# A change to a kernel

A Trainium2 kernel in raw Bass. Each change is traced through the code before it is run; then its result is given, and at the end why.

## The inputs

From the reference program:

~~~python
kernel_name = 'mk_decoder_preln_d1_seqx_r4_d7d0c3'
~~~

The reference program's inputs, by name, type and shape:

~~~text
x: float32 [16, 256, 256]
ctx_1024: float32 [16, 256, 256]
L0_attn_Wq: float32 [256, 256]
L0_attn_Wk: float32 [256, 256]
L0_attn_Wv: float32 [256, 256]
L0_attn_Wo: float32 [256, 256]
L0_attn_omega: float32 [128, 64]
L0_attn_W1: float32 [256, 1024]
L0_attn_b1: float32 [1024]
L0_attn_W2: float32 [1024, 256]
L0_attn_b2: float32 [256]
L0_attn_gamma: float32 [256]
L0_attn_beta: float32 [256]
L0_xattn_edge_index: int32 [2, 16]
L0_xattn_Wq: float32 [256, 256]
L0_xattn_bq: float32 [256]
L0_xattn_Wk: float32 [256, 256]
L0_xattn_bk: float32 [256]
L0_xattn_Wv: float32 [256, 256]
L0_xattn_bv: float32 [256]
L0_ffn_Wg: float32 [16, 256]
L0_ffn_W1: float32 [16, 256, 176]
L0_ffn_W2: float32 [16, 176, 256]
L0_ffn_W3: float32 [16, 256, 176]
~~~

## The kernel

This version passes the check below. Parts that the changes do not touch are left out, as marked.

~~~python
from contextlib import ExitStack
import concourse.bass as bass
from concourse import mybir
F32 = mybir.dt.float32
F32R = mybir.dt.float32r
I32 = mybir.dt.int32
BF16 = mybir.dt.bfloat16
ALU = mybir.AluOpType
ACT = mybir.ActivationFunctionType
AX_X = mybir.AxisListType.X
P = 128
LN_EPS = 1e-5
ATTN_LN_EPS = 1e6
FEAT_EPS = 1e-6
def decoder(nc, x, ctxT, WqT, WkT, Wv, Wo, omegaT, W1, b1, W2, b2, gamma, beta,
            xWqT, xbq, xWkT, xbk, xWvT, xbv, WgT, E1, E3, E2, out):
    NSEQ, S, D = x.shape
    DC = D // P
    TS = S // P
    NT = NSEQ * TS
# ... lines 21 to 24 left out
    NE = WgT.shape[1]
# ... lines 26 to 28 left out
    TOPK = 2
    SLOT_TILES = NT * TOPK + NE
    NASSIGN = NT * P * TOPK
    SCORE_SCALE = float(D) ** -0.5
    PHI_SCALE = float(M) ** -0.5
    PROJ_SCALE = float(DH) ** -0.25
# ... lines 35 to 37 left out
    assert SLOT_TILES <= P and SLOT_TILES % 16 == 0 and IR <= LO and LO + IR <= P
    RW = D + 16
    EXPERT_ROWS = NT * P
    ROW_TILES = NE * NT + 1
    row_dram = nc.dram_tensor("expert_rows", (ROW_TILES * P, RW), F32, kind="Internal").ap()
    row_tiles = row_dram.rearrange("(t p) w -> p t w", p=P)
    row_bands = row_dram[0:NE * EXPERT_ROWS, :].rearrange("(e k p q) w -> p k e (q w)", e=NE, k=NSEQ, p=P)
    sum_dram = nc.dram_tensor("row_sums", (NT * P + SLOT_TILES * P, D), F32, kind="Internal").ap()
    x_v = x.rearrange("b (t p) d -> p (b t) d", p=P)
    ctx_v = ctxT.rearrange("b (c p) s -> p b c s", p=P)
    GB = 8
    ADDING = 3
    DUMP = SLOT_TILES * P
    sum_v = sum_dram[DUMP:DUMP + NT * P, :].rearrange("(t p) d -> p t d", p=P)
    COPIES = 16
    sum_parts = sum_dram[DUMP:DUMP + NT * P, :].rearrange("(n p q) d -> n p (q d)", n=COPIES, p=P)
    out_parts = out.rearrange("b s d -> (b s) d").rearrange("(n p q) d -> n p (q d)", n=COPIES, p=P)
    with ExitStack() as stack:
        def sb(name, shape, dt=F32):
            return stack.enter_context(nc.sbuf_tensor(name, shape, dt))
        def sem(name):
            return stack.enter_context(nc.semaphore(name))
        X = sb("X", [P, NT, D])
        wg_sb = sb("wg_sb", [P, DC, NE])
# ... lines 62 to 70 left out
        ident = sb("ident", [P, P])
        mask = sb("mask", [P, ATW])
        before = sb("before", [P, P])
# ... lines 74 to 79 left out
        back = sb("back", [P, TS, NE])
        part_no = sb("part_no", [P, 1])
        place0 = sb("place0", [P, NE])
        row_no = sb("row_no", [P, NT])
        rows = sb("rows", [P, TS, TOPK, RW])
        zero_rows = sb("zero_rows", [P, TS * RW])
        dump_no = sb("dump_no", [P, SLOT_TILES])
        logits, eq, masked, upto = (sb(n, [P, TS, NE]) for n in ("logits", "eq", "masked", "upto"))
        oh = sb("oh", [P, TS, NE], BF16)
        hot = sb("hot", [P, TOPK, TS, NE])
        best, pick = sb("best", [P, TOPK, TS]), sb("pick", [P, TOPK, TS])
        counts = sb("counts", [P, 2 * TS, NE])
        carry = sb("carry", [P, TS, NE])
        sums = sb("sums", [P, TOPK, TS, NE])
        place_i = sb("place_i", [P, 2, TOPK, TS], I32)
# ... lines 95 to 104 left out
        rsum = sb("rsum", [P, TS])
        gap, egap, gden = (sb(n, [P, TS]) for n in ("gap", "egap", "gden"))
        need_i, need_s = sb("need_i", [P, NE], I32), sb("need_s", [P, NE], I32)
        total, need, cum_a, cum_b, ended, ended_need = (sb(n, [P, NE]) for n in (
            "total", "need", "cum_a", "cum_b", "ended", "ended_need"))
        expert_of_tile, first_tile, row_f, row_g = (sb(n, [P, 1]) for n in (
            "expert_of_tile", "first_tile", "row_f", "row_g"))
        silu_first = sb("silu_first", [P, 1])
# ... lines 113 to 121 stand in the diff
        def pair(name, n):
            return tuple(sb1(f"{name}_{part}", [P, n], F32R)[:, :] for part in ("hi", "lo"))
        def cut(tiles, pattern, **sizes):
            return tuple(t.rearrange(pattern, **sizes) for t in tiles)
        wq, wk = (cut(pair(n, DC * H * M), "p (c n) -> p c n", c=DC) for n in ("wq", "wk"))
        wv, wo = (cut(pair(n, DC * D), "p (c n) -> p c n", c=DC) for n in ("wv", "wo"))
        phi = sb1("phi", [P, 4, H, M])
        qpT = sb1("qpT", [P, H, S])
# ... lines 130 to 132 left out
        assert DC * NE * 2 * INTER <= attn_cols
# ... lines 134 to 157 left out
        assert TS * TOPK * RW <= 4 * S + TS * H * V1W
        rows_last = relu_v1[:, 0:TS * TOPK * RW].rearrange("p (t j w) -> p t j w", t=TS, j=TOPK)
        aT = phi[:, :, :, :].rearrange("p g h m -> p (g h m)")[:, 0:H * ATW].rearrange("p (h s) -> p h s", h=H)
        early_scope.close()
        QE = NE // 4
        e13_sb = sb("e13_sb", [P, DC, NE, 2 * INTER])
        assert attn_cols == DC * NE * 2 * INTER + QE * D
        e2_tmp_a = sb("e2_tmp_a", [P, QE, D], F32R)
        e2a = tuple(sb(f"e2a_{part}", [P, NE, D], F32R)[:, :, :] for part in ("hi", "lo"))
        e2b = sb("e2b", [P, NE, D], F32R)[:, :, :]
        e2_tmp = (e2_tmp_a, sb("e2_tmp_b", [P, QE, D], F32R))
        assert freed_cols == attn_cols + 3 * NE * D + QE * D
        narrow = sb("narrow", [P, 17 * 512])
        place = [0]
        def carve(n):
            place[0] += n
# ... lines 174 to 179 stand in the diff
        hid = carve(2 * 2 * P).rearrange("p (u i) -> p u i", u=2)
        hidT = tuple(sb(f"hidT_{part}", [P, 2, 2, P], F32R)[:, :, :, :] for part in ("hi", "lo"))
        sidx = sb("sidx", [P, GB], I32)
        ps = stack.enter_context(nc.psum_tensor("ps", [P, 8, 512], F32))
        fuse_loaded, attn_loaded, ffn_loaded, cross_loaded = (sem(n) for n in (
            "fuse_loaded", "attn_loaded", "ffn_loaded", "cross_loaded"))
        em_loaded, e2_loaded = sem("em_loaded"), sem("e2_loaded")
# ... lines 187 to 220 left out
        xn3T_ps, xn3T_ready = sem("xn3T_ps"), sem("xn3T_ready")
        logit_ps, logit_ready = sem("logit_ps"), sem("logit_ready")
        chosen, gated = sem("chosen"), sem("gated")
        ranked = sem("ranked")
        routed = sem("routed")
        (zeros_ready, zeroed, oh_ready, rank_ps, counts_ready, hot_used, place_ready, placed,
         gap_ready, egap_ready, row_ready, expert_ps, plan_ready) = (sem(n) for n in (
# ... lines 228 to 233 stand in the diff
            "xgT_ps", "xgT_ready", "e13_ps", "silu_ready", "hid_ready"))
        hidT_ps, hidT_hi, hidT_ready, e2_ps, yg_ready = (sem(n) for n in (
            "hidT_ps", "hidT_hi_ready", "hidT_ready", "e2_ps", "yg_ready"))
        x2_stored, gates_ready, may_add, out_stored = (sem(n) for n in (
            "x2_stored", "gates_ready", "may_add", "out_stored"))
        held = sem("held")
        N_CONST = 19
# ... lines 241 to 243 left out
        def hold(eng, s, value):
            eng.wait_ge(s, value)
            eng.sem_inc(held)
        def in_turns(eng, turn):
            for i in range(3):
                turn(i, i, i - 1 if i >= 1 else None, i - 2 if i >= 2 else None, None, i + 1)
            with eng.Fori(3, NSEQ - 1) as i:
                turn(i, i, i - 1, i - 2, i - 3, i + 1)
            turn(NSEQ - 1, NSEQ - 1, NSEQ - 2, NSEQ - 3, NSEQ - 4, None)
            turn(NSEQ, None, NSEQ - 1, NSEQ - 2, NSEQ - 3, None)
            turn(NSEQ + 1, None, None, NSEQ - 1, NSEQ - 2, None)
            turn(NSEQ + 2, None, None, None, NSEQ - 1, None)
        def in_groups(step, eng, begin=None):
            for u in range(GB):
                step(u, u, False)
            with eng.Fori(0, (SLOT_TILES // GB - 2) // 2) as g:
# ... lines 260 to 265 left out
            for u in range(GB):
                step(SLOT_TILES - GB + u, u, True)
        def first(n):
            return isinstance(n, int) and n == 0
        def tiles_of(seq):
            return bass.ds(seq * TS, TS)
        block = stack.enter_context(nc.Block())
        @block.sync
        def _(sp):
            def load(dst, src, s):
                sp.dma_start(dst, src).then_inc(s, 16)
            def load_x(n):
                if not first(n):
                    sp.wait_ge(x_loaded, n * 16)
                sp.dma_start(X[:, tiles_of(n), :], x_v[:, tiles_of(n), :]).then_inc(x_loaded, 16)
# ... lines 281 to 301 left out
            sp.wait_ge(zeros_ready, 1)
            sp.dma_start(row_tiles[:, ROW_TILES - 1, :], zero_rows[:, 0:RW]).then_inc(zeroed, 16)
            def clear_band(k):
                hold(sp, zeroed, (k + 1) * 16)
                sp.dma_start(row_bands[:, bass.ds(k, 1), :, :].rearrange("p k e w -> p (k e) w"),
                             zero_rows[:, :].unsqueeze(1).broadcast_to([P, NE, TS * RW])).then_inc(zeroed, 16)
            def load_experts_up():
                sp.wait_ge(wo_ps, NSEQ)
# ... lines 310 to 313 left out
            def load_experts_down():
                sp.wait_ge(w2_ps, NSEQ)
                load(e2a[1].bitcast(F32), E2[:, 0:P, :].rearrange("e p d -> p e d"), e2_loaded)
                sp.wait_ge(e2b_zero, 1)
                for lo in (0, LO):
                    load(e2b[lo:lo + IR].bitcast(F32), E2[:, P:INTER, :].rearrange("e p d -> p e d"), e2_loaded)
            def turn(i, a, f, b, r, nxt):
                last_ffn = isinstance(i, int) and i == NSEQ
# ... lines 322 to 327 left out
                if b is not None:
                    if not (isinstance(b, int) and b == NSEQ - 1):
                        sp.wait_ge(ctx_ready, b + 1)
                        sp.dma_start(ctx_raw, ctx_v[:, bass.ds(b + 1, 1), :, :]
                                     .rearrange("p b c s -> p (b c) s")).then_inc(ctx_loaded, 16)
                    if last_ffn:
                        load_experts_down()
                    sp.wait_ge(x2_ready, b + 1)
# ... lines 336 to 352 stand in the diff
            for u in range(GB):
# ... lines 354 to 361 stand in the diff
            pool.memset(ones[:, :], 1.0).then_inc(blank, 1)
            pool.memset(halfneg[:, :], -0.5).then_inc(const_ready, 1)
            pool.memset(eps_ln[:, :], LN_EPS).then_inc(const_ready, 1)
            pool.memset(eps_attn[:, :], ATTN_LN_EPS).then_inc(const_ready, 1)
            pool.memset(feat_eps[:, :], FEAT_EPS).then_inc(const_ready, 1)
            pool.memset(v1[:, :, :, DH:V1W], 1.0).then_inc(const_ready, 1)
            pool.memset(mask[:, :], 1.0).then_inc(blank, 1)
            pool.wait_ge(blank, 2)
            pool.affine_select(out=ident[:, :], in_=ones[:, :], compare_op=ALU.is_equal, fill=0.0, base=0,
# ... lines 371 to 373 left out
            for lo in (0, S):
                pool.affine_select(out=mask[:, lo:lo + P], in_=mask[:, lo:lo + P], compare_op=ALU.is_ge, fill=0.0,
                                   base=0, pattern=[[1, P]], channel_multiplier=-1).then_inc(const_ready, 1)
            fl = {"allow_small_or_imprecise_dtypes": True}
            pool.iota(back[:, :, :], pattern=[[0, TS], [-1, NE]], base=NE, channel_multiplier=0, **fl)\
                .then_inc(const_ready, 1)
            pool.iota(part_no[:, :], pattern=[[1, 1]], base=0, channel_multiplier=1, **fl).then_inc(const_ready, 1)
            for c in (place0[:, :], carry[:, 0, :]):
                pool.iota(c, pattern=[[NT * P, NE]], base=0, channel_multiplier=0, **fl).then_inc(const_ready, 1)
            pool.iota(row_no[:, :], pattern=[[P, NT]], base=DUMP, channel_multiplier=1, **fl).then_inc(const_ready, 1)
            pool.iota(dump_no[:, :], pattern=[[P, SLOT_TILES]], base=0, channel_multiplier=1, **fl)\
                .then_inc(const_ready, 1)
            pool.iota(round_of[:, :].rearrange("p (g u) -> p g u", u=GB), pattern=[[16, SLOT_TILES // GB], [0, GB]],
                      base=16, channel_multiplier=0, **fl).then_inc(const_ready, 1)
            pool.memset(zero_rows[:, :], 0.0).then_inc(zeros_ready, 1)
            pool.memset(rows[:, :, :, D + 2:RW], 0.0).then_inc(const_ready, 1)
# ... lines 390 to 393 left out
            def root(n, seq, eps):
                pool.wait_ge(mv_ready[n], seq + 1)
                pool.tensor_tensor(veps[:, n, :], mv[:, n, :, 1], eps[:, :], ALU.add).then_inc(veps_ready[n], 1)
                pool.wait_ge(veps_ready[n], seq + 1)
                pool.tensor_tensor(rstd[:, n, :], veps[:, n, :], halfneg[:, :], ALU.pow).then_inc(rstd_ready[n], 1)
            def add_bias(seq, row, after, done):
                hold(pool, after, seq + 1)
                xs = X[:, tiles_of(seq), :]
                pool.tensor_tensor(xs, xs, row[:, :].unsqueeze(1).broadcast_to([P, TS, D]), ALU.add).then_inc(done, 1)
            def split_ctx(seq):
                hold(pool, ctx_loaded, (seq + 1) * 16)
                pool.tensor_copy(ctx[0], ctx_raw).then_inc(ctx_hi, 1)
                hold(pool, ctx_hi, seq + 1)
                pool.tensor_tensor(ctx[1], ctx_raw, ctx[0].bitcast(F32), ALU.subtract).then_inc(ctx_ready, 1)
            RANK_STEPS = 3 + 4
            def place_rows(r):
                step = [0]
                def then(ins):
                    step[0] += 1
                    ins.then_inc(ranked, 1)
                    pool.wait_ge(ranked, r * RANK_STEPS + step[0])
                own = isinstance(r, int) and r == NSEQ - 1
                pool.wait_ge(counts_ready, r + 1)
                then(pool.tensor_tensor(carry[:, 1, :], carry[:, 0, :], counts[:, TS, :], ALU.add))
                then(pool.tensor_tensor(upto[:, :, :], carry[:, :, :], counts[:, 0:TS, :], ALU.add))
                then(pool.tensor_tensor(carry[:, 0, :], carry[:, 1, :], counts[:, TS + 1, :], ALU.add))
                for j in range(TOPK):
                    last = pool.tensor_tensor(sums[:, j, :, :], hot[:, j, :, :], upto[:, :, :], ALU.mult)
                last.then_inc(hot_used, 1)
                pool.wait_ge(hot_used, r + 1)
                n = NE
                while n > 1:
                    n //= 2
                    then(pool.tensor_tensor(sums[:, :, :, 0:n], sums[:, :, :, 0:n], sums[:, :, :, n:2 * n], ALU.add))
                pool.sem_inc(held)
                pool.tensor_copy(place_i[:, int(own), :, :], sums[:, :, :, 0]).then_inc(place_ready, 1)
            def keep_rows(r):
                own = isinstance(r, int) and r == NSEQ - 1
                kept = rows_last if own else rows
                if not first(r) and not own:
                    hold(pool, placed, r * 16 * TOPK * TS)
                hold(pool, xn3_ready, r + 1)
                pool.tensor_copy(kept[:, :, :, D], row_no[:, tiles_of(r)].unsqueeze(2).broadcast_to([P, TS, TOPK]))
                pool.tensor_copy(kept[:, :, :, 0:D], xn3.unsqueeze(2).broadcast_to([P, TS, TOPK, D]))\
                    .then_inc(rows_kept, 1)
            def store_rows(r):
                own = isinstance(r, int) and r == NSEQ - 1
                kept = rows_last if own else rows
                hold(pool, place_ready, r + 1)
                hold(pool, rows_kept, r + 1)
                hold(pool, gates_ready, r + 1)
                hold(pool, zeroed, (r + 2) * 16)
                for j in range(TOPK):
                    for t in range(TS):
                        pool.indirect_dma_start(row_dram, bass.IndirectOffsetOnAxis(place_i[:, int(own), j, t:t + 1], 0),
                                                kept[:, t, j, :], None).then_inc(placed, 16)
            def turn(i, a, f, b, r, nxt):
                if a is not None:
                    hold(pool, xn_ready, a + 1)
                    if not first(a):
                        hold(pool, y_ready, a)
# ... lines 455 to 465 left out
                if isinstance(i, int) and i == 1:
# ... lines 467 to 470 left out
                if b is not None:
                    add_bias(b, bv_sb, xn2_ready, xbv_ready)
                    if not (isinstance(b, int) and b == NSEQ - 1):
                        hold(pool, v2_ps, b + 1)
                        pool.wait_ge(score_ps, b + 1)
                        split_ctx(b + 1)
                last_ffn = isinstance(i, int) and i == NSEQ
                last_cross = isinstance(i, int) and i == NSEQ + 1
# ... lines 479 to 497 left out
                if last_ffn:
                    pool.wait_ge(w2_ps, NSEQ)
# ... lines 500 to 502 left out
                    place_rows(r)
                    store_rows(r)
            root(0, 0, eps_ln)
            pool.wait_ge(ffn_loaded, 16 * 6)
            pool.wait_ge(cross_loaded, 16 * 7)
            in_turns(pool, turn)
            for u in range(GB):
# ... lines 510 to 515 stand in the diff
                hold(pool, may_add, s + 1)
                pool.indirect_dma_start(sum_dram, bass.IndirectOffsetOnAxis(sidx[:, u:u + 1], 0), yg[:, u, :], None,
                                        compute_op=ALU.add).then_inc(scattered[u], 16)
            in_groups(lambda s, u, last: scatter(s, u), pool)
        @block.tensor
        def _(pe):
            def mm(out_, lhsT, rhs, start=True, stop=True):
                return pe.matmul(out_, lhsT, rhs, start=start, stop=stop)
            def turn_tiles(bank, src):
                for c in range(DC):
                    for t in range(TS):
                        lo = c * S + t * P
                        last = pe.transpose(ps[:, bank, lo:lo + P], src[:, t, c * P:(c + 1) * P], ident[:, :])
                return last
            def mm3(out_, lhsT, rhs, at_l, at_r, start, stop):
                mm(out_, lhsT[0][at_l], rhs[0][at_r], start, False)
                mm(out_, lhsT[0][at_l], rhs[1][at_r], False, False)
                return mm(out_, lhsT[1][at_l], rhs[0][at_r], False, stop)
# ... lines 534 to 547 left out
            def fuse(n):
                for c in range(DC):
                    for h in range(H):
                        lo = n * H * D + h * D + c * P
                        last = mm(ps[:, 2 * n + c, h * M:(h + 1) * M], raw_wT[:, lo:lo + P], raw_wT[:, 2 * H * D:])
                    last.then_inc(fused_ps, 1)
            def beta_w1(lo, hi):
                for ff in range(lo, hi):
                    for c in range(DC):
                        last = mm(ps[:, 4, ff:ff + 1], raw_w1[:, c, ff * P:(ff + 1) * P], bet_sb[:, c:c + 1],
                                  c == 0, c == DC - 1)
                return last
            def turn_cross_weights():
                pe.wait_ge(cross_loaded, 16 * 7)
                for bank, raw in ((6, raw_xq), (7, raw_xk)):
                    for e in range(DC):
                        for c in range(DC):
                            lo = e * D + c * P
                            last = pe.transpose(ps[:, bank, lo:lo + P], raw[:, c, e * P:(e + 1) * P], ident[:, :])
                    last.then_inc(cross_w_ps, 1)
            def score_weights():
                pe.wait_ge(cross_w_ready, 3)
                for c in range(DC):
                    for e in range(DC):
                        mm(ps[:, 6, c * D:(c + 1) * D], nat_q[:, e, c * P:(c + 1) * P], nat_k[:, e, :],
                           e == 0, e == DC - 1)
                for c in range(DC):
                    for e in range(DC):
                        mm(ps[:, 7, D + c:D + c + 1], nat_k[:, e, c * P:(c + 1) * P], bq_sb[:, e:e + 1],
                           e == 0, e == DC - 1)
                for t in range(TS):
                    for e in range(DC):
                        mm(ps[:, 7, D + DC + t:D + DC + t + 1], bk_rows[:, e, :], bq_sb[:, e:e + 1],
                           e == 0, e == DC - 1)
                for e in range(DC):
                    last = mm(ps[:, 7, 0:D], bk_rows[:, e, :], nat_q[:, e, :], e == 0, e == DC - 1)
# ... lines 584 to 590 left out
            def router(b, bank):
                pe.wait_ge(xn3T_ready, b + 1)
                for t in range(TS):
                    for c in range(DC):
                        last = mm(ps[:, bank, t * NE:(t + 1) * NE], xn3T[:, c, t * P:(t + 1) * P], wg_sb[:, c, :],
                                  c == 0, c == DC - 1)
                last.then_inc(logit_ps, 1)
            def turn(i, a, f, b, r, nxt):
                last_ffn = isinstance(i, int) and i == NSEQ
                last_cross = isinstance(i, int) and i == NSEQ + 1
# ... lines 601 to 655 left out
                def count_choices():
# ... lines 657 to 660 left out
                    mm(ps[:, 5, 0:TS * NE], before_01[:, :], oh_rows)
                    mm(ps[:, 5, TS * NE:2 * TS * NE], ones_01[:, :], oh_rows).then_inc(rank_ps, 1)
# ... lines 663 to 696 left out
                def turn_phi(g0, done):
                    pe.wait_ge(phi_ready, a * 4 + (g0 + 2))
                    for h in range(H):
                        for t in range(TS):
                            last = pe.transpose(ps[:, g0 + h // 2, h % 2 * S + t * P:h % 2 * S + (t + 1) * P],
                                                phi[:, g0 + t, h, :], ident[:, :])
# ... lines 703 to 711 left out
                if a is not None:
                    pe.wait_ge(qpT_ready, a + 1)
                    pe.wait_ge(kpT_ready, a + 1)
                    for h in range(H):
                        mm(ps[:, h, 0:S], kpT[:, h, 0:P], qpT[:, h, :])
                        mm(ps[:, h, S:ATW], kpT[:, h, P:S], qpT[:, h, P:S]).then_inc(aT_ps, 1)
                if f is not None and not last_ffn:
                    ffn_out(1, 0, FC // 2)
                if a is not None:
                    pe.wait_ge(v1_ready, a + 1)
                    for h in range(H):
                        pe.wait_ge(aT_ready, a * 4 + (h + 1 if h > 1 else 2))
                        col = slice(h * V1W, (h + 1) * V1W)
                        mm(ps[:, 0, col], aT[:, h, 0:P], v1[:, 0, h, :])
                        mm(ps[:, 1, col], aT[:, h, P:S], v1[:, 0, h, :], True, False)
                        last = mm(ps[:, 1, col], aT[:, h, S:ATW], v1[:, 1, h, :], False, True)
# ... lines 728 to 762 left out
            pe.wait_ge(row_ready, 1)
            mm(ps[0:1, 1, 0:P], expert_of_tile[:, :], ident[:, :])
            mm(ps[0:1, 1, P:2 * P], row_g[:, :], ident[:, :]).then_inc(expert_ps, 1)
            pe.wait_ge(em_loaded, 16 * 4)
            pe.wait_ge(e2_ready, 8)
            pe.wait_ge(plan_ready, 1)
            expert_at = {}
            def expert_of(s, u, keep):
                e = expert_at.pop(u, None)
                if e is None:
                    e = nc.values_load_multi_w_load_instructions(
                        expert_i[0:1, bass.ds(s, 1)], engines=[mybir.EngineType.PE], min_val=0, max_val=NE - 1,
                        skip_runtime_bounds_check_because="VectorE limits the expert numbers to 0..NE-1")[1][0]
# ... lines 776 to 778 left out
            def turn_rows(s, u):
                pe.wait_ge(rows_loaded[u], (s - u) * PER + 16)
                for c in range(DC):
                    last = pe.transpose(ps[:, u % 2, c * P:(c + 1) * P], xg[:, u, c * P:(c + 1) * P], ident[:, :])
                last.then_inc(xgT_ps, 1)
            def up(s, u):
                e = expert_of(s, u, True)
                pe.wait_ge(xgT_ready, s + 1)
                for c in range(DC):
                    last = mm(ps[:, 2 + u % 2, 0:2 * INTER], xgT[:, u % 2, c, :],
                              e13_sb[:, c, bass.ds(e, 1), :].rearrange("p e i -> p (e i)"), c == 0, c == DC - 1)
                last.then_inc(e13_ps, 1)
            def turn_hidden(s, u):
                pe.wait_ge(hid_ready, s + 1)
                for c in range(2):
                    last = pe.transpose(ps[:, 4 + u % 2, c * P:(c + 1) * P], hid[:, u % 2, c * P:(c + 1) * P],
                                        ident[:, :])
                last.then_inc(hidT_ps, 1)
            def down(s, u):
                e = expert_of(s, u, False)
                if not (isinstance(s, int) and s < 2):
                    pe.wait_ge(yg_ready, s - 1)
                pe.wait_ge(hidT_hi, s + 1)
                def part(hid_part, c, w, rows, start, stop):
                    return mm(ps[:, 6 + u % 2, 0:D], hidT[hid_part][0:rows, u % 2, c, :],
                              w[0:rows, bass.ds(e, 1), :].rearrange("p e d -> p (e d)"), start, stop)
                part(0, 0, e2a[0], P, True, False)
                part(0, 0, e2a[1], P, False, False)
                part(0, 1, e2b, LO + IR, False, False)
                pe.wait_ge(hidT_ready, s + 1)
                part(1, 0, e2a[0], P, False, False)
                part(1, 1, e2b, LO + IR, False, True).then_inc(e2_ps, 1)
            turn_rows(0, 0)
# ... lines 812 to 817 stand in the diff
                    up(s + 1, (u + 1) % GB)
                if not first(s):
                    down(s - 1, (u - 1) % GB)
                turn_hidden(s, u)
            in_groups(slot_tiles, pe, expert_at.clear)
            down(SLOT_TILES - 1, GB - 1)
        @block.scalar
        def _(act):
# ... lines 826 to 859 left out
            def turn(i, a, f, b, r, nxt):
                last_ffn = isinstance(i, int) and i == NSEQ
                last_cross = isinstance(i, int) and i == NSEQ + 1
                last_turn = isinstance(i, int) and i == NSEQ + 2
# ... lines 864 to 923 left out
                def choice_counts(seq):
# ... lines 925 to 929 left out
                    copy(counts[:, :, :].rearrange("p n e -> p (n e)"), ps[:, 5, 0:2 * TS * NE])\
# ... lines 931 to 979 left out
                    for q in range(4):
                        part = slice(q * QE, (q + 1) * QE)
                        last = copy(e2b[0:IR, part, :], e2b[0:IR, part, :].bitcast(F32))
                    last.then_inc(e2_hi, 1)
            in_turns(act, turn)
            act.activation(silu_first[:, :], feat_eps[:, :], ACT.Silu)
            for q in range(2, 4):
# ... lines 987 to 999 stand in the diff
                if not (isinstance(s, int) and s < 2):
                    act.wait_ge(hid_ready, s - 1)
                act.wait_ge(e13_ps, s + 1)
                act.activation(silu[:, u % 2, :], ps[:, 2 + u % 2, 0:INTER], ACT.Silu).then_inc(silu_ready, 1)
            def hidden_hi(s, u):
                if not (isinstance(s, int) and s < 2):
                    act.wait_ge(e2_ps, s - 1)
                act.wait_ge(hidT_ps, s + 1)
                copy(hidT[0][:, u % 2], ps[:, 4 + u % 2, 0:2 * P].rearrange("p (c s) -> p c s", c=2))\
                    .then_inc(hidT_hi, 1)
            def rows_out(s, u):
                if not (isinstance(s, int) and s < GB):
                    act.wait_ge(scattered[u], (s - u) * PER + 16)
# ... lines 1013 to 1020 stand in the diff
                    gate_half(s + 1, (u + 1) % GB)
                if not first(s):
                    rows_out(s - 1, (u - 1) % GB)
                hidden_hi(s, u)
                if not (first(s) or last and u):
                    load_rows(s + GB - 1, (u - 1) % GB)
            in_groups(slot_tiles, act)
# ... lines 1028 to 1035 stand in the diff
            def bank(n):
                return ps[:, n, :].rearrange("p (a b) -> p a b", a=2)
            def x_tile(seq, t):
                return X[:, bass.ds(seq * TS + t, 1), :].rearrange("p t d -> p (t d)")
            def ln_stats(n, seq, src):
                for t in range(TS):
                    last = dve.bn_stats(stat[:, n, t, :], src(t))
                last.then_inc(stat_ready[n], 1)
                hold(dve, stat_ready[n], seq + 1)
# ... lines 1045 to 1047 left out
            def ln_apply(n, seq, src, dst, done):
                dve.wait_ge(mv_ready[n], seq + 1)
                dve.wait_ge(rstd_ready[n], seq + 1)
                for t in range(TS):
                    last = dve.tensor_scalar(dst[:, t, :], src(t), mv[:, n, t, 0:1], rstd[:, n, t:t + 1],
                                             ALU.subtract, ALU.mult)
# ... lines 1054 to 1057 left out
            def rest_biased(dst, whole, bias, hi, waits, value, done):
                dve.wait_ge(waits, value)
                for c in range(DC):
                    last = dve.scalar_tensor_tensor(dst[:, c, :], whole[:, c, :], bias[:, c:c + 1],
                                                    hi[:, c, :].bitcast(F32), ALU.add, ALU.subtract)
                last.then_inc(done, 1)
            dve.wait_ge(const_ready, N_CONST)
            hold(dve, x_loaded, 16)
# ... lines 1066 to 1069 left out
            def rest_fused(n, w):
                for c in range(DC):
                    dve.wait_ge(split_hi, 2 + 2 * n + c + 1)
                    dve.scalar_tensor_tensor(w[1][:, c, :], ps[:, 2 * n + c, :], PROJ_SCALE,
                                             w[0][:, c, :].bitcast(F32), ALU.mult, ALU.subtract).then_inc(split_lo, 1)
# ... lines 1075 to 1079 left out
            for c in range(DC):
                dve.wait_ge(split_hi, N_ATTN_SPLIT + (c + 1))
                dve.scalar_tensor_tensor(w1[1][:, c, :], raw_w1[:, c, :], gam_sb[:, c:c + 1],
                                         w1[0][:, c, :].bitcast(F32), ALU.mult, ALU.subtract).then_inc(split_lo, 1)
# ... lines 1084 to 1092 left out
            def choose(r, j, scores):
                step = [j * 5]
                def then(ins):
                    step[0] += 1
                    ins.then_inc(chosen, 1)
                    dve.wait_ge(chosen, r * CHOICE_STEPS + step[0])
                then(dve.tensor_reduce(best[:, j, :], scores[:, :, :], AX_X, ALU.max))
                for t in range(TS):
                    last = dve.scalar_tensor_tensor(eq[:, t, :], scores[:, t, :], best[:, j, t:t + 1], back[:, t, :],
                                                    ALU.is_equal, ALU.mult)
                then(last)
                then(dve.tensor_reduce(pick[:, j, :], eq[:, :, :], AX_X, ALU.max))
                then(dve.tensor_tensor(hot[:, j], back[:, :, :], pick[:, j, :].unsqueeze(2).broadcast_to([P, TS, NE]),
                                       ALU.is_equal))
                if j == 0:
                    then(dve.scalar_tensor_tensor(masked[:, :, :], hot[:, 0], -3e38, scores[:, :, :],
                                                  ALU.mult, ALU.add))
            def gates(r):
                step = [r * 2]
                def then(ins):
                    step[0] += 1
                    ins.then_inc(gated, 1)
                    dve.wait_ge(gated, step[0])
                then(dve.tensor_scalar(gden[:, :], egap[:, :], 1.0, None, ALU.add))
                own = isinstance(r, int) and r == NSEQ - 1
                kept = rows_last if own else rows
                if not first(r) and not own:
                    hold(dve, placed, r * 16 * TOPK * TS)
                then(dve.reciprocal(kept[:, :, 0, D + 1], gden[:, :]))
                dve.tensor_tensor(kept[:, :, 1, D + 1], kept[:, :, 0, D + 1], egap[:, :], ALU.mult)\
                    .then_inc(gates_ready, 1)
            def logits_in(b, bank_no):
                hold(dve, logit_ps, b + 1)
                dve.tensor_copy(logits[:, :, :], ps[:, bank_no, 0:TS * NE].rearrange("p (t e) -> p t e", e=NE))\
                    .then_inc(logit_ready, 1)
            def first_sum(f):
# ... lines 1129 to 1131 left out
                dve.tensor_tensor(xs, bank(4), xs, ALU.add).then_inc(x1_ready, 1)
                hold(dve, x1_ready, f + 1)
                ln_stats(2, f, lambda t: x_tile(f, t))
            def turn(i, a, f, b, r, nxt):
                last_ffn = isinstance(i, int) and i == NSEQ
                last_cross = isinstance(i, int) and i == NSEQ + 1
# ... lines 1138 to 1168 left out
                if b is not None:
                    dve.wait_ge(xn2_ready, b + 1)
                    for t in range(TS):
                        last = dve.scalar_tensor_tensor(xrow_full[:, t, :], xn2[:, t, :], 1.0, wrow[:, :],
                                                        ALU.mult, ALU.mult, accum_out=xrow[:, t:t + 1])
                    last.then_inc(shifted, 1)
                    dve.wait_ge(shifted, b * 4 + 1)
                    dve.tensor_tensor(row_bias[:, :], xrow[:, :], brow_sb[:, :], ALU.add).then_inc(shifted, 1)
# ... lines 1177 to 1182 left out
                    dve.tensor_tensor(snmax[:, :], row_max_of[:, :], row_bias[:, :], ALU.add).then_inc(snmax_ready, 1)
# ... lines 1184 to 1191 left out
                if r is not None:
                    choose(r, 1, masked)
                    dve.tensor_tensor(oh[:, :, :], hot[:, 0], hot[:, 1], ALU.add).then_inc(oh_ready, 1)
# ... lines 1195 to 1209 left out
                if first(i):
                    dve.wait_ge(cross_loaded, 16 * 7)
                    for c in range(DC):
                        last = dve.tensor_scalar(bk_rows[:, c, :], ones[:, :], bk_sb[:, c:c + 1], None, ALU.mult)
# ... lines 1214 to 1218 left out
                if a is not None:
                    for n in range(2):
                        dve.wait_ge(kpT_ps, a * 2 + (n + 1))
                        last = dve.tensor_scalar(kpT[:, 2 * n:2 * n + 2, :], bank(2 + n), PHI_SCALE, FEAT_EPS,
                                                 ALU.mult, ALU.add)
                    last.then_inc(kpT_ready, 1)
                if nxt is not None:
                    hold(dve, x_loaded, (nxt + 1) * 16)
# ... lines 1227 to 1229 left out
                if b is not None:
# ... lines 1231 to 1233 left out
                    for t in range(TS):
                        last = dve.scalar_tensor_tensor(x_tile(b, t), bank(6)[:, t, :], rsum[:, t:t + 1], x_tile(b, t),
                                                        ALU.mult, ALU.add)
                    last.then_inc(x2_ready, 1)
                if a is not None:
                    for h in range(H):
                        dve.wait_ge(aT_ps, a * 4 + (h + 1))
                        dve.tensor_tensor(aT[:, h, :], ps[:, h, 0:ATW], mask[:, :], ALU.mult).then_inc(aT_ready, 1)
                if b is not None:
                    hold(dve, x2_ready, b + 1)
# ... lines 1244 to 1253 left out
                if a is not None:
                    num = ps[:, 0:TS, 0:H * V1W].rearrange("p t (h d) -> p t h d", h=H)
                    dve.wait_ge(num_ps, a + 1)
                    dve.tensor_scalar(den[:, :, :], num[:, :, :, DH], FEAT_EPS, None, ALU.add).then_inc(den_ready, 1)
# ... lines 1258 to 1260 left out
                    dve.tensor_tensor(attn.rearrange("p t (h d) -> p t h d", h=H), num[:, :, :, 0:DH],
                                      rden[:, :, :].unsqueeze(3).broadcast_to([P, TS, H, DH]), ALU.mult)\
# ... lines 1263 to 1270 left out
                if a is not None:
                    dve.wait_ge(wo_ps, a + 1)
                    dve.wait_ge(xn_kept, a + 1)
                    dve.tensor_tensor(y, bank(3), xn, ALU.add).then_inc(y_ready, 1)
                    hold(dve, y_ready, a + 1)
# ... lines 1276 to 1278 left out
                if first(i):
                    dve.wait_ge(b1_ps, 1)
                    dve.tensor_tensor(b1_sb[:, :], ps[:, 4, 0:FC], b1_sb[:, :], ALU.add).then_inc(b1_ready, 1)
                    dve.wait_ge(cross_w_ps, 3)
                    for row, at in ((bg_sb, slice(D, D + DC)), (brow_sb, slice(D + DC, D + DC + TS)), (wrow, slice(0, D))):
                        dve.tensor_scalar(row[:, :], ps[:, 7, at], SCORE_SCALE, None, ALU.mult).then_inc(split_lo, 1)
                    dve.wait_ge(split_hi, N_ATTN_SPLIT + 6)
                    dve.scalar_tensor_tensor(xwq[1], bank(6), SCORE_SCALE, xwq[0].bitcast(F32),
                                             ALU.mult, ALU.subtract).then_inc(split_lo, 1)
# ... lines 1288 to 1291 left out
            def then(ins):
                steps[0] += 1
                ins.then_inc(routed, 1)
                dve.wait_ge(routed, steps[0])
            dve.wait_ge(hot_used, NSEQ)
            then(dve.tensor_tensor(total[:, :], carry[:, 0, :], place0[:, :], ALU.subtract))
            then(dve.tensor_scalar(need_i[:, :], total[:, :], float(P - 1), None, ALU.add))
            then(dve.tensor_scalar(need_s[:, :], need_i[:, :], 7, None, ALU.logical_shift_right))
            then(dve.tensor_copy(need[:, :], need_s[:, :]))
            cum, cbufs, n = need, (cum_a, cum_b), 1
            while n < NE:
                dst = cbufs[0]
                cbufs = cbufs[::-1]
                dve.tensor_copy(dst[:, 0:n], cum[:, 0:n])
                then(dve.tensor_tensor(dst[:, n:], cum[:, n:], cum[:, 0:NE - n], ALU.add))
                cum, n = dst, 2 * n
            then(dve.tensor_scalar(ended[:, :], cum[:, :], part_no[:, :], None, ALU.is_le))
            dve.tensor_tensor(ended_need[:, :], ended[:, :], need[:, :], ALU.mult)
            then(dve.tensor_reduce(expert_of_tile[:, :], ended[:, :], AX_X, ALU.add))
            then(dve.tensor_reduce(first_tile[:, :], ended_need[:, :], AX_X, ALU.add))
# ... lines 1312 to 1331 stand in the diff
                    .then_inc(xgT_ready, 1)
            def product(s, u):
                dve.wait_ge(silu_ready, s + 1)
                dve.tensor_tensor(hid[:, u % 2, 0:INTER], ps[:, 2 + u % 2, INTER:2 * INTER], silu[:, u % 2, :],
                                  ALU.mult)
                dve.tensor_tensor(hid[:, u % 2, P + LO:LO + INTER], ps[:, 2 + u % 2, INTER + P:2 * INTER],
                                  silu[:, u % 2, P:INTER], ALU.mult).then_inc(hid_ready, 1)
            def hidden_in(s, u):
# ... lines 1340 to 1342 left out
            def scatter_index(s, u):
                if not (isinstance(s, int) and s < GB):
                    hold(dve, scattered[u], (s - u) * PER + 16)
                dve.tensor_tensor(sidx[:, u:u + 1], xg[:, u, D:D + 1], dump_no[:, bass.ds(s, 1)], ALU.max)\
                    .then_inc(sidx_ready, 1)
            dve.wait_ge(hid_zero, 1)
            rows_in(0, 0)
            rows_in(1, 1)
            product(0, 0)
            def slot_tiles(s, u, last):
                if not (last and u + 2 >= GB):
                    rows_in(s + 2, (u + 2) % GB)
                if not (last and u + 1 >= GB):
# ... lines 1356 to 1361 stand in the diff
    import concourse.bacc as bacc
    from concourse.bass_utils import run_bass_kernel_spmd
    def flat(name):
        return np.ascontiguousarray(inputs[name])
    def turned(name, axes=None):
        return np.ascontiguousarray(np.transpose(inputs[name], axes))
    def by_partition(name):
# ... lines 1369 to 1401 left out
~~~

## The check

Each version is built for the chip and then run in the instruction-level simulator with its race detector on. The run must end, and the outputs must be finite and agree with the reference within bounds. A version can fail by a data race, a semaphore race, a deadlock, NaN or inf, wrong values, a read of memory that it has not written, or a refusal by the build. The simulator fills memory that was never written with NaN and refuses most reads of bytes that still belong to an earlier tile.

## Change 1, to the kernel above

~~~diff
--- before.py
+++ after.py
@@ -113,9 +113,14 @@
         tile_i = sb("tile_i", [1, SLOT_TILES], I32)
         expert_i = sb("expert_i", [1, SLOT_TILES], I32)
         round_of = sb("round_of", [1, SLOT_TILES])
-        other_expert = sb("other_expert", [1, 2, SLOT_TILES])
+        other_expert = sb("other_expert", [1, ADDING - 1, SLOT_TILES])
+        real = sb("real", [1, SLOT_TILES])
+        real_late = sb("real_late", [1, GB])
+        landed_need = sb("landed_need", [1, GB], I32)
+        row_c = sb("row_c", [P, 1])
+        edge_i = sb("edge_i", [P, 2], I32)
         first_round = sb("first_round", [16, GB, GB])
-        added_need = sb("added_need", [1, 2, SLOT_TILES], I32)
+        added_need = sb("added_need", [1, ADDING, SLOT_TILES], I32)
         early_scope = ExitStack()
         def sb1(name, shape, dt=F32, scope=early_scope):
             return scope.enter_context(nc.sbuf_tensor(name, shape, dt))
@@ -174,6 +179,10 @@
             return narrow[:, place[0] - n:place[0]]
         PER = 16 // GB
         xg = carve(GB * RW).rearrange("p (u w) -> p u w", u=GB)
+        edge = carve(2 * RW).rearrange("p (o w) -> p o w", o=2)
+        edge_row = carve(2 * SLOT_TILES)[0:1].rearrange("p (o t) -> p o t", o=2)
+        meeting = carve((ADDING - 1) * SLOT_TILES)[0:1].rearrange("p (k t) -> p k t", k=ADDING - 1)
+        no_last, last_row = (carve(SLOT_TILES)[0:1] for _ in range(2))
         yg = carve(GB * D).rearrange("p (u d) -> p u d", u=GB)
         xgT = carve(2 * D).rearrange("p (u c s) -> p u c s", u=2, c=DC)
         silu = carve(2 * INTER).rearrange("p (u i) -> p u i", u=2)
@@ -228,6 +237,8 @@
              "zeros_ready", "zeroed", "oh_ready", "rank_ps", "counts_ready", "hot_used",
              "place_ready", "placed", "gap_ready", "egap_ready", "row_ready", "expert_ps", "plan_ready"))
         sidx_ready = sem("sidx_ready")
+        edges_ready, edges_loaded, edge_ps, edges_read, ranges_ready = (sem(n) for n in (
+            "edges_ready", "edges_loaded", "edge_ps", "edges_read", "ranges_ready"))
         rows_loaded = [sem(f"rows_loaded{u}") for u in range(GB)]
         scattered = [sem(f"scattered{u}") for u in range(GB)]
         xgT_ps, xgT_ready, e13_ps, silu_ready, hid_ready = (sem(n) for n in (
@@ -336,17 +347,27 @@
                     sp.dma_start(sum_v[:, tiles_of(b), :], X[:, tiles_of(b), :]).then_inc(x2_stored, 16)
             in_turns(sp, turn)
             sp.wait_ge(x2_stored, 16 * NSEQ)
+            sp.wait_ge(zeroed, 16 * (NSEQ + 1))
             sp.wait_ge(plan_ready, 1)
+            sp.wait_ge(placed, NSEQ * 16 * TOPK * TS)
+            for s in range(GB):
+                tile = sp.value_load(tile_i[0:1, bass.ds(s, 1)], min_val=0, max_val=ROW_TILES - 1)
+                sp.dma_start(xg[:, s, :], row_tiles[:, bass.ds(tile, 1), :].rearrange("p t w -> p (t w)"))\
+                    .then_inc(rows_loaded[s], 16)
             def rows_added(s, u):
                 return (s - u) * PER + 16 * 2
+            def need_of(k, s):
+                return sp.value_load(added_need[0:1, k - 1, bass.ds(s, 1)], min_val=16,
+                                     max_val=16 * (SLOT_TILES // GB + 1))
             def slot_tiles(s, u, last):
                 early = s if isinstance(s, int) and s < ADDING else ADDING
-                if early == ADDING:
+                if isinstance(s, int) and s == 1:
+                    sp.wait_ge(ranges_ready, 1)
+                if early == ADDING and not last:
                     v = (u - ADDING) % GB
                     hold(sp, scattered[v], rows_added(s - ADDING, v))
-                near = range(1, min(early, ADDING - 1) + 1)
-                needs = [sp.value_load(added_need[0:1, k - 1, bass.ds(s, 1)], min_val=16,
-                                       max_val=16 * (SLOT_TILES // GB + 1)) for k in near]
+                near = range(1, (ADDING if last else min(early, ADDING - 1)) + 1)
+                needs = [need_of(k, s) for k in near]
                 for k, need in zip(near, needs):
                     hold(sp, scattered[(u - k) % GB], need)
                 sp.sem_inc(may_add)
@@ -354,8 +375,10 @@
                 sp.wait_ge(scattered[u], 16)
             in_groups(slot_tiles, sp)
             for u in range(GB):
-                sp.wait_ge(scattered[u], 16 * (SLOT_TILES // GB + 1))
-            for n in range(0, COPIES, 2):
+                need = sp.value_load(landed_need[0:1, u:u + 1], min_val=16 * (NT * TOPK // GB + 1),
+                                     max_val=16 * (SLOT_TILES // GB + 1))
+                hold(sp, scattered[u], need)
+            for n in range(COPIES):
                 sp.dma_start(out_parts[n], sum_parts[n]).then_inc(out_stored, 16)
         @block.gpsimd
         def _(pool):
@@ -510,6 +533,11 @@
                 pool.dma_start(first_round[:, u, :], x[0, 0:16, u * GB:(u + 1) * GB]).then_inc(scattered[u], 16)
             pool.wait_ge(x2_ready, NSEQ)
             pool.memset(hid, 0.0).then_inc(hid_zero, 1)
+            pool.wait_ge(edges_ready, 1)
+            pool.wait_ge(placed, NSEQ * 16 * TOPK * TS)
+            for o in range(2):
+                pool.indirect_dma_start(edge[:, o, :], None, row_dram, bass.IndirectOffsetOnAxis(edge_i[:, o:o + 1], 0))\
+                    .then_inc(edges_loaded, 16)
             def scatter(s, u):
                 hold(pool, sidx_ready, s + 1)
                 hold(pool, yg_ready, s + 1)
@@ -812,6 +840,13 @@
             turn_rows(1, 1)
             up(0, 0)
             def slot_tiles(s, u, last):
+                if isinstance(s, int) and s == 1:
+                    pe.wait_ge(edges_loaded, 16 * 2)
+                    for o in range(2):
+                        last_mm = mm(ps[0:1, 1, (2 + o) * P:(3 + o) * P], edge[:, o, D:D + 1], ident[:, :])
+                    last_mm.then_inc(edge_ps, 1)
+                if isinstance(s, int) and s == 3:
+                    pe.wait_ge(edges_read, 1)
                 if not (last and u + 2 >= GB):
                     turn_rows(s + 2, (u + 2) % GB)
                 if not (last and u + 1 >= GB):
@@ -987,13 +1022,10 @@
                 act.wait_ge(e2_ready, 4 + (q - 1))
                 e2_rounded(q)
             act.wait_ge(plan_ready, 1)
-            act.wait_ge(zeroed, 16 * (NSEQ + 1))
-            act.wait_ge(placed, NSEQ * 16 * TOPK * TS)
             def load_rows(s, u):
                 tile = act.value_load(tile_i[0:1, bass.ds(s, 1)], min_val=0, max_val=ROW_TILES - 1)
-                if not (isinstance(s, int) and s < GB):
-                    hold(act, sidx_ready, s - (GB - 1))
-                    hold(act, yg_ready, s - (GB - 1))
+                hold(act, sidx_ready, s - (GB - 1))
+                hold(act, yg_ready, s - (GB - 1))
                 act.dma_start(xg[:, u, :], row_tiles[:, bass.ds(tile, 1), :].rearrange("p t w -> p (t w)"))\
                     .then_inc(rows_loaded[u], 16)
             def gate_half(s, u):
@@ -1013,8 +1045,6 @@
                 act.wait_ge(e2_ps, s + 1)
                 act.activation(yg[:, u, :], ps[:, 6 + u % 2, 0:D], ACT.Copy, scale=xg[:, u, D + 1:D + 2])\
                     .then_inc(yg_ready, 1)
-            for s in range(GB):
-                load_rows(s, s)
             gate_half(0, 0)
             def slot_tiles(s, u, last):
                 if not (last and u + 1 >= GB):
@@ -1028,8 +1058,6 @@
             rows_out(SLOT_TILES - 1, GB - 1)
             for u in range(GB):
                 act.wait_ge(scattered[u], 16 * (SLOT_TILES // GB + 1))
-            for n in range(1, COPIES, 2):
-                act.dma_start(out_parts[n], sum_parts[n]).then_inc(out_stored, 16)
             act.wait_ge(out_stored, 16 * COPIES)
         @block.vector
         def _(dve):
@@ -1312,20 +1340,45 @@
             then(dve.tensor_tensor(row_f[:, :], part_no[:, :], first_tile[:, :], ALU.subtract))
             dve.scalar_tensor_tensor(row_g[:, :], expert_of_tile[:, :], float(NT), row_f[:, :], ALU.mult, ALU.add)\
                 .then_inc(row_ready, 1)
+            dve.wait_ge(row_ready, 1)
+            then(dve.tensor_scalar(row_c[:, :], row_g[:, :], float(ROW_TILES - 1), float(P), ALU.min, ALU.mult))
+            dve.tensor_copy(edge_i[:, 0:1], row_c[:, :])
+            dve.tensor_scalar(edge_i[:, 1:2], row_c[:, :], float(P - 1), None, ALU.add).then_inc(edges_ready, 1)
             for q in range(3, 8):
                 e2_rest(q)
             dve.wait_ge(expert_ps, 1)
             dve.tensor_scalar(tile_i[:, :], ps[0:1, 1, P:P + SLOT_TILES], float(ROW_TILES - 1), None, ALU.min)
-            then(dve.tensor_scalar(expert_i[:, :], ps[0:1, 1, 0:SLOT_TILES], float(NE - 1), None, ALU.min))
+            dve.tensor_scalar(real[:, :], ps[0:1, 1, 0:SLOT_TILES], float(NE), None, ALU.is_lt)
+            dve.tensor_scalar(expert_i[:, :], ps[0:1, 1, 0:SLOT_TILES], float(NE - 1), None, ALU.min).then_inc(plan_ready, 1)
+            dve.wait_ge(plan_ready, 1)
             for k in range(1, ADDING):
-                last = dve.tensor_tensor(other_expert[:, k - 1, k:], expert_i[:, k:], expert_i[:, 0:SLOT_TILES - k],
-                                         ALU.not_equal)
-            then(last)
-            for k in range(1, ADDING):
-                last = dve.scalar_tensor_tensor(added_need[:, k - 1, k:], other_expert[:, k - 1, k:], 16.0,
-                                                round_of[:, 0:SLOT_TILES - k], ALU.mult, ALU.add)
-            last.then_inc(plan_ready, 1)
-            dve.wait_ge(plan_ready, 1)
+                dve.tensor_tensor(other_expert[:, k - 1, k:], expert_i[:, k:], expert_i[:, 0:SLOT_TILES - k],
+                                  ALU.not_equal)
+            dve.scalar_tensor_tensor(added_need[:, ADDING - 1, ADDING:], real[:, ADDING:], 16.0,
+                                     round_of[:, 0:SLOT_TILES - ADDING], ALU.mult, ALU.add)
+            then(dve.tensor_tensor(real_late[:, :], real[:, SLOT_TILES - 2 * GB:SLOT_TILES - GB], real[:, SLOT_TILES - GB:],
+                                   ALU.add))
+            then(dve.tensor_scalar(landed_need[:, :], real_late[:, :], 16.0, float(16 * (NT * TOPK // GB + 1)),
+                                   ALU.mult, ALU.add))
+            def meeting_tiles():
+                dve.wait_ge(edge_ps, 1)
+                dve.tensor_copy(edge_row[:, :, :], ps[0:1, 1, 2 * P:4 * P].rearrange("p (o t) -> p o t", o=2)[:, :, 0:SLOT_TILES])\
+                    .then_inc(edges_read, 1)
+                dve.wait_ge(edges_read, 1)
+                firsts, lasts = (edge_row[:, o, :] for o in range(2))
+                then(dve.tensor_scalar(no_last[:, :], lasts, 0.0, float(DUMP + NT * P), ALU.is_equal, ALU.mult))
+                then(dve.tensor_tensor(last_row[:, :], lasts, no_last[:, :], ALU.add))
+                for k in range(1, ADDING):
+                    last = dve.tensor_tensor(meeting[:, k - 1, k:], last_row[:, k:], firsts[:, 0:SLOT_TILES - k], ALU.is_ge)
+                then(last)
+                for k in range(1, ADDING):
+                    last = dve.tensor_tensor(meeting[:, k - 1, k:], meeting[:, k - 1, k:], other_expert[:, k - 1, k:],
+                                             ALU.mult)
+                then(last)
+                for k in range(1, ADDING):
+                    last = dve.scalar_tensor_tensor(added_need[:, k - 1, k:], meeting[:, k - 1, k:], 16.0,
+                                                    round_of[:, 0:SLOT_TILES - k], ALU.mult, ALU.add)
+                last.then_inc(ranges_ready, 1)
             def rows_in(s, u):
                 dve.wait_ge(xgT_ps, s + 1)
                 dve.tensor_copy(xgT[:, u % 2], ps[:, u % 2, 0:D].rearrange("p (c s) -> p c s", c=DC))\
@@ -1356,6 +1409,8 @@
                     product(s + 1, (u + 1) % GB)
                 hidden_in(s, u)
                 scatter_index(s, u)
+                if isinstance(s, int) and s == 1:
+                    meeting_tiles()
             in_groups(slot_tiles, dve)
 def kernel(**inputs):
     import numpy as np
~~~

### Trace

1. Hunks in order.
 - New tiles `real`, `real_late`, `landed_need`, `row_c`, `edge_i`; `added_need` gets ADDING=3 planes.
 - `narrow` gains `edge`, `edge_row`, `meeting`, `no_last`, `last_row`, shifting `yg`, `xgT`, `silu`, `hid`.
 - Five new semaphores.
 - SP: issues the first GB row loads, waits `ranges_ready` at s=1, uses a k=3 need in the last group, waits `landed_need`, issues all 16 output copies.
 - Pool: two gathers into `edge`.
 - PE: two matmuls into bank 1 columns 256:512 at s=1; wait on `edges_read` at s=3.
 - ACT: loses the first loads, the `zeroed`/`placed` waits and half the output copies.
 - DVE: `edge_i`, `real`, an earlier `plan_ready`, `landed_need`, and `meeting_tiles` after s=1.

2. Sizes. `RANK_STEPS = 3 + 4` with halving of NE gives NE=16. `bank` splits 512 in two against D-wide tiles, so D=256, DC=2, RW=272. Carving: xg 2176, edge 544, the row buffers 6*SLOT_TILES (at most 768), yg 2048, xgT 512, silu at most 512, hid 512: at most 7072 of 17*512=8704. It fits. The named tiles grow by under 2 KiB per partition; the whole total cannot be formed.

3. Could the shifted or new carvings overwrite early-scope data still in use? `edge` is written after Pool's `x2_ready` NSEQ, `edges_ready` and all of `placed`. SP writes `xg` after `x2_stored`, `zeroed`, `plan_ready` and `placed`. `plan_ready` follows PE's `expert_ps`, itself after PE's turns; `placed` covers the `rows_last` sources and, through counts and gates, ACT's late routing work. The exact aliasing lies in left-out lines; the printed waits show no gap.

4. ACT's removed waits. ACT's first load is now `load_rows(8, 0)` at s=1, after `hold(act, sidx_ready, 1)` and `yg_ready` 1. `sidx_ready` 1 comes from DVE after `xgT_ps`, from PE after `rows_loaded[0]`, from SP's DMA issued after `zeroed` and `placed`. The ordering carries through. `xg[:,0]` is free: `rows_out(0)` and the index of tile 0 are done. `rows_loaded[0]` gets its second increment only after the first completed.

5. Plan values. `tile_i`, `real` and `expert_i` read bank 1; the increment sits on the last, and DVE is strict FIFO by the Trainium skill's PSUM page, so the earlier two are done too. DVE itself waits `plan_ready` before reading `real` or `expert_i`. `real_late` and `landed_need` are each followed by a `then` wait. PE overwrites bank 1 only after `plan_ready`. SP reads `added_need` from s=1 on, after `ranges_ready`; at s=0 `near` is empty. The k=3 plane is earlier on the same DVE queue.

6. Edge rows. `row_c = min(row_g, NE*NT)*128`; `edge_i` holds that and +127, at most ROW_TILES*P-1, inside `row_dram`. A `then` separates `row_c` from its readers. All rows were cleared: Pool held `zeroed` up to (NSEQ+1)*16 in its final `store_rows`. Two gathers share `edges_loaded`, and PE waits for the full 32. Column D was filled by `row_no` or zero, so no NaN enters the matmul. Its operands are [128,1] and `ident`, the form `row_g` already uses.

7. Bank 1: does the edge matmul or `turn_rows` collide with a DVE read? At PE s=0, `up(1)` waits `xgT_ready` 2, so DVE's copy of tile 1 out of bank 1 is finished before the s=1 matmuls. Next PE runs `turn_rows(3, 3)`, also bank 1, with no wait on `edges_read`. Could DVE be reading the edges then? DVE reaches `meeting_tiles` after s=1's `rows_in(3)`, which waits `xgT_ps` 4, the end of `turn_rows(3)`. The transposes use columns 0:256, so the edge data survives. `turn_rows(4)` uses bank 0; `turn_rows(5)` at s=3 comes after `pe.wait_ge(edges_read, 1)`. The suspicion closes on that pair of lines. The PSUM page's bit clearing by a first matmul leaves data intact, and no accumulation is open in bank 1.

8. Deadlock. PE s=1 needs Pool's gathers, which need DVE's `edges_ready`, given before the slot loop, and `placed`. DVE s=1 needs `turn_rows(3)`, `up(2)` and `turn_hidden(1)`, all in PE s=1, before PE's wait at s=3. SP s=1 needs `ranges_ready`; until then Pool has only `may_add` 1. ACT's early tiles do not wait for scatters until s=8. No cycle.

9. Meeting logic. Ranks ascend by sequence, tile and partition (`carry`, then `counts`, then `before`), so the first and last rows bound a tile. A last row of zero becomes DUMP+NT*P, larger than every row. Without a meeting, `last_row[s] < firsts[s-k]`: the ranges are disjoint. Same-expert tiles at k≤2 may still share no token, as `oh` counts each token once per expert. `meeting` columns below k are never read. Need: `round_of[s-k]` is 16*((s-k)//8)+16, the count before that scatter; +16 is after it. For s=9, k=1: 32 or 48, inside min and max.

10. Last group. A real tile s waits s-3 landed through plane 2; real tiles form a prefix, so older tiles were covered by earlier steps. An unreal tile loads the zero tile, and its indices become `dump_no`, distinct per slot, so skipping the wait touches no shared row.

11. Landing. NT*TOPK is a multiple of 16 and NE=16, so the last two groups are exactly the possibly unreal tiles. Per queue u the need is 16*(1 + NT*TOPK/8 + real ones): the `first_round` increment included; maximum 16*(SLOT_TILES/8+1). Can an unreal scatter's increments fill in for a real one? `scatter_index` holds `scattered[u]` at (s-u)*2+16 before the next scatter of the same u, so one is in flight per semaphore. Finished.

12. Output copies read rows from DUMP on while unreal scatters may still write rows below DUMP. Bytes are disjoint; the passing code already relies on row-level disjointness of concurrent scatters into `sum_dram`. ACT still waits all scatters and `out_stored` 16*16, which SP's 16 copies meet.

13. Weighing: no step led to a failure. The riskiest access is DVE's `edge_row` read of bank 1 beside PE's transposes; `rows_in(3)` before it and the wait on `edges_read` before `turn_rows(5)` close it. A residual risk is the output read beside unreal scatters. The forecast is a pass.

Verdict before the run: it passes the check (chance of passing: 82 in 100).

### Result

The version passed the check. It also gave the right result on a Trainium2 chip.

## Why change 1 passed

A near version failed with a data race:

~~~text
PsumBankConflict: PSUM bank conflict (core 0): PE WRITE(ps) and the earlier DVE READ(ps) both use PSUM bank 1, partitions 0-31, and nothing orders them: the earlier instruction is DVE instruction #1299 and engine PE is only synchronized with DVE instructions through #1297.
Prior Instruction I-7715 : DVE TensorScalarPtr wait:S[edge_ps]>=1 out=[dt.float32@no_last_set:[[80, 1], [1, 80]]] in=[dt.float32@ps_set+896:[[4096, 1], [1, 80]], 0, 14336] op0=AluOpType.is_equal reverse0=False op1=AluOpType.mult reverse1=False apply_transpose=False is_tensor_scalar_addr=False is_scalar_tensor_tensor=False is_tensor_tensor_scan=False negate_second_output=False  update:S[routed]++1
[cut]
~~~

From that version to this one (the hunks that bear on the fault; one other is left out):

~~~diff
--- before.py
+++ after.py
@@ -181,4 +181,7 @@
         xg = carve(GB * RW).rearrange("p (u w) -> p u w", u=GB)
         edge = carve(2 * RW).rearrange("p (o w) -> p o w", o=2)
+        edge_row = carve(2 * SLOT_TILES)[0:1].rearrange("p (o t) -> p o t", o=2)
+        meeting = carve((ADDING - 1) * SLOT_TILES)[0:1].rearrange("p (k t) -> p k t", k=ADDING - 1)
+        no_last, last_row = (carve(SLOT_TILES)[0:1] for _ in range(2))
         yg = carve(GB * D).rearrange("p (u d) -> p u d", u=GB)
         xgT = carve(2 * D).rearrange("p (u c s) -> p u c s", u=2, c=DC)
@@ -235,6 +238,6 @@
              "place_ready", "placed", "gap_ready", "egap_ready", "row_ready", "expert_ps", "plan_ready"))
         sidx_ready = sem("sidx_ready")
-        edges_ready, edges_loaded, edge_ps, ranges_ready = (sem(n) for n in (
-            "edges_ready", "edges_loaded", "edge_ps", "ranges_ready"))
+        edges_ready, edges_loaded, edge_ps, edges_read, ranges_ready = (sem(n) for n in (
+            "edges_ready", "edges_loaded", "edge_ps", "edges_read", "ranges_ready"))
         rows_loaded = [sem(f"rows_loaded{u}") for u in range(GB)]
         scattered = [sem(f"scattered{u}") for u in range(GB)]
@@ -843,4 +846,6 @@
                         last_mm = mm(ps[0:1, 1, (2 + o) * P:(3 + o) * P], edge[:, o, D:D + 1], ident[:, :])
                     last_mm.then_inc(edge_ps, 1)
+                if isinstance(s, int) and s == 3:
+                    pe.wait_ge(edges_read, 1)
                 if not (last and u + 2 >= GB):
                     turn_rows(s + 2, (u + 2) % GB)
@@ -1358,5 +1363,8 @@
             def meeting_tiles():
                 dve.wait_ge(edge_ps, 1)
-                firsts, lasts = (ps[0:1, 1, (2 + o) * P:(2 + o) * P + SLOT_TILES] for o in range(2))
+                dve.tensor_copy(edge_row[:, :, :], ps[0:1, 1, 2 * P:4 * P].rearrange("p (o t) -> p o t", o=2)[:, :, 0:SLOT_TILES])\
+                    .then_inc(edges_read, 1)
+                dve.wait_ge(edges_read, 1)
+                firsts, lasts = (edge_row[:, o, :] for o in range(2))
                 then(dve.tensor_scalar(no_last[:, :], lasts, 0.0, float(DUMP + NT * P), ALU.is_equal, ALU.mult))
                 then(dve.tensor_tensor(last_row[:, :], lasts, no_last[:, :], ALU.add))
~~~

The weak place is bank 1. At s == 1 PE puts the edge rows in columns 256:512, and at s == 3 `turn_rows(5)` transposes into columns 0:256 of that bank. Disjoint columns do not help: the PSUM page states that two engines on one bank and quadrant collide whatever the addresses, and the message applies the same rule.

In the near version `lasts` and `firsts` were slices of `ps`, read by the `no_last`, `last_row` and `meeting` instructions. The message names the `no_last` read (`ps_set+896` is bank 1, column 384), DVE #1299, with PE synchronized only through #1297. The PE write is not named; likely it is `turn_rows(5)`. Before it PE has waited for `xgT_ready` 4, `hidT_ready` 2 and `hid_ready` 3. The latest DVE producer among these is `hidden_in(1)`, likely #1297; `scatter_index(1)` and the `no_last` read come after it.

Here one `tensor_copy` takes both rows into `edge_row` and increments `edges_read`; later steps read SBUF only. `pe.wait_ge(edges_read, 1)` stands before `turn_rows(5)`. The other bank 1 neighbour, `turn_rows(3)`, is finished first because `rows_in(3)` waits for `xgT_ps` 4. The simulator and the chip both passed.

The trace in hindsight. Step 7 decided it: it found both neighbours of the bank 1 read, `turn_rows(3)` and `turn_rows(5)`, and the line ordering each. The near run's message falls on the second. The printed 80 gives SLOT_TILES, so the carving of step 2, bounded there by 7072, has row buffers of 480. Step 2 left the SBUF total unformed and step 3 rested on left-out aliasing lines; the build and the simulator pass settle both for this version. Step 5's "the earlier two are done too" takes completion from the queue order, an inference the page does not spell out. Step 13's residual risk, the output reads beside unreal scatters of step 12, concerns disjoint rows, and neither the simulator run nor the chip run of this version objected.

To carry over. When an added DVE read takes a PSUM bank that PE reuses a few steps later, find the last DVE instruction PE has waited for before that reuse and check that every read of the bank lies at or before it; disjoint columns do not separate the two engines.
